# A change to a kernel

A Trainium2 kernel in raw Bass. Each change is traced through the code before it is run; then its result is given, and at the end why.

## The inputs

From the reference program:

~~~python
kernel_name = 'mk_xattn_ffn_d1_seqx_r8_14cac1'
~~~

The reference program's inputs, by name, type and shape:

~~~text
x: float32 [2, 256, 256]
ctx_512: float32 [2, 512, 64]
L0_xattn_Wq: float32 [2048, 256]
L0_xattn_w_kc_q: float32 [16, 128, 192]
L0_xattn_w_kc_kv: float32 [16, 128, 64]
L0_xattn_W_qr: float32 [16, 192, 64]
L0_xattn_W_kr: float32 [16, 64, 64]
L0_xattn_Wo: float32 [256, 2048]
L0_ffn_pweight: float32 [256, 256, 4]
L0_ffn_nweight: float32 [256, 256, 4]
L0_ffn_exps: float32 [4]
L0_ffn_bexps: float32 [4]
L0_ffn_mask_weight: float32 [4]
L0_ffn_scale: float32 [1]
L0_ffn_pbias: float32 [256, 4]
L0_ffn_nbias: float32 [256, 4]
L0_ffn_biasscale: float32 [1]
~~~

## The kernel

This version passes the check below. Lines that stand in the diff are not repeated here, as marked.

~~~python
from contextlib import ExitStack
import concourse.bass as bass
from concourse import mybir
from concourse.alu_op_type import AluOpType as ALU
import numpy as np
B, S, D = 2, 256, 256
L, DC = 512, 64
H, K, CQ, R = 16, 128, 192, 64
NB = 4
P = 128
TT = S // P
T = B * TT
LT = L // P
# ... lines 14 to 26 stand in the diff
    return STEPS * p + STEPS - 1 + b
def xattn_ffn_kernel(nc, x, ctx_512, Wq, w_kc_q, w_kc_kv, W_qr, W_kr, Wo, pweight, nweight, exps, bexps,
                     mask_weight, scale, pbias, nbias, biasscale, rope_cos, rope_sin, out):
    f32 = mybir.dt.float32
    f32r = mybir.dt.float32r
    ACT = mybir.ActivationFunctionType
    AX = mybir.AxisListType.X
    x_dram = x.rearrange("b (t p) d -> p (b t) d", p=P)
    out_dram = out.rearrange("b (t p) d -> p (b t) d", p=P)
    ctx_dram = ctx_512.rearrange("b (t p) d -> p (b t) d", p=P)
# ... lines 37 to 46 stand in the diff
    nb_dram = nbias.rearrange("(t o) n -> o t n", o=P)
    with ExitStack() as stack:
        def sb(name, shape, dt=f32):
            return stack.enter_context(nc.sbuf_tensor(name, shape, dt))
        def bank(name):
            return stack.enter_context(nc.psum_tensor(name, [P, 512], f32))
        def sem(name):
            return stack.enter_context(nc.semaphore(name))
        x_rows = sb("x_rows", [P, T, D])
        ctx_rows = sb("ctx_rows", [P, B * LT, DC])
# ... lines 57 to 67 stand in the diff
        nb = sb("nb", [P, DT, NB])
        bits = sb("bits", [P, 4, NB])
        mask_t = sb("mask_t", [P, NB])
        scales = sb("scales", [P, 2])
        ident = sb("ident", [P, P])
        neg_half = sb("neg_half", [P, T])
        stats = sb("stats", [P, T, 6])
        moments = sb("moments", [P, T, 2])
# ... lines 76 to 87 stand in the diff
        v = sb("v", [P, D])
        m_t = sb("m_t", [P, D])
        m = sb("m", [P, DT, 2 * DC])
        q_hl = sb("q_hl", [P, 2 * B, S], f32r)
        n_all = sb("n_all", [P, NP, D])
        neg_max = sb("neg_max", [P, TILES])
        row_sum = sb("row_sum", [P, TILES])
        row_inv = sb("row_inv", [P, TILES])
        probs = sb("probs", [P, TILES, L])
        probs_t = sb("probs_t", [P, B, LT, 2, S])
        ctx_t = sb("ctx_t", [P, NP, T * P])
        w_ffn = sb("w_ffn", [P, DT, D])
        w_ffn_t = sb("w_ffn_t", [P, DT, D])
        b_raw = sb("b_raw", [P, DT])
        b_col = sb("b_col", [P, DT])
        b_rows = sb("b_rows", [P, D])
        x2 = sb("x2", [P, T, D])
        x2b = sb("x2b", [P, T, D])
        h_t = sb("h_t", [P, 2, D])
        y = sb("y", [P, T, D])
        score_bank = [bank("score0"), bank("score1")]
# ... lines 109 to 115 stand in the diff
        zeros_made = sem("zeros_made")
        rstd_made = sem("rstd_made")
        dve_chain = sem("dve_chain")
        pool_chain = sem("pool_chain")
        act_chain = sem("act_chain")
# ... lines 121 to 129 stand in the diff
        work_made = sem("work_made")
        work_taken = sem("work_taken")
        q_hi_made = sem("q_hi_made")
        scored = sem("scored")
        max_made = sem("max_made")
        exp_made = sem("exp_made")
        inv_made = sem("inv_made")
        inv_seen = sem("inv_seen")
        norm_made = sem("norm_made")
        transposed = sem("transposed")
        probs_taken = sem("probs_taken")
        ctx_made = sem("ctx_made")
        ctx_taken = sem("ctx_taken")
        tanh_made = sem("tanh_made")
        ffn_w_made = sem("ffn_w_made")
        bias_made = sem("bias_made")
        ffn_w_transposed = sem("ffn_w_transposed")
        ffn_w_taken = sem("ffn_w_taken")
        bias_spread = sem("bias_spread")
        bias_taken = sem("bias_taken")
        attn_out = sem("attn_out")
        x2_made = sem("x2_made")
        h_transposed = sem("h_transposed")
        h_taken = sem("h_taken")
        ffn_out = sem("ffn_out")
        x2b_made = sem("x2b_made")
        y_made = sem("y_made")
        stored = sem("stored")
        block = stack.enter_context(nc.Block())
        @block.sync
# ... lines 160 to 195 stand in the diff
            def link(instruction):
                chain[0] += 1
                instruction.then_inc(pool_chain, 1)
                pool.wait_ge(pool_chain, chain[0])
            pool.memset(wkr[:], 0.0).then_inc(zeros_made, 1)
            link(pool.memset(neg_half[:], -0.5))
# ... lines 202 to 209 stand in the diff
                e = probs[:, j, :]
                pool.tensor_scalar(e, e, row_inv[:, j:j + 1], 1.0, ALU.mult, ALU.mult).then_inc(norm_made, 1)
            with pool.Fori(0, NP) as i:
# ... lines 213 to 219 stand in the diff
                    pool.wait_ge(bias_taken, 1)
                pool.wait_ge(x2_made, t + 1)
# ... lines 222 to 230 stand in the diff
                act.dma_start(scales[:, n:n + 1], vec.rearrange("(a n) -> a n", a=1).broadcast_to([P, 1]))\
# ... lines 232 to 243 stand in the diff
                act.wait_ge(work_made, count)
                for h in range(2):
                    last = act.activation(q_hl[0:64, 2 * b + h, :], g[64 * h:64 * h + 64, 0:S], ACT.Copy)
                last.then_inc(q_hi_made, 1)
            def exponentials(t, j):
                act.wait_ge(max_made, t + 1)
                act.activation(probs[:, j, :], score_bank[j % 2][:], ACT.Exp, bias=neg_max[:, j:j + 1],
                               accum_out=row_sum[:, j:j + 1]).then_inc(exp_made, 1)
            def take_transposed(t, j):
                act.wait_ge(transposed, t + 1)
                b, h, tt = j // (2 * TT), j // TT % 2, j % TT
                act.activation(probs_t[:, b, :, h, tt * P:tt * P + P],
                               trans_bank[j % 2][:].rearrange("p (l t) -> p l t", l=LT),
                               ACT.Copy).then_inc(probs_taken, 1)
            def one_pair(i, first=False, last=False):
                for j in range(TILES):
# ... lines 260 to 283 stand in the diff
        @block.vector
        def _(dve):
            chain = [0]
            def link(instruction):
                chain[0] += 1
                instruction.then_inc(dve_chain, 1)
                dve.wait_ge(dve_chain, chain[0])
            def norm_stats(rows, t):
                link(dve.bn_stats(stats[:, t, :], rows[:, t, :]))
                link(dve.bn_aggr(moments[:, t, :], stats[:, t, :]))
            def norm_apply(rows, t, count):
# ... lines 295 to 336 stand in the diff
                for h in range(2):
                    last = dve.tensor_tensor(q_hl[64:128, 2 * b + h, :], g[64 * h:64 * h + 64, 0:S],
                                             q_hl[0:64, 2 * b + h, :].bitcast(f32), ALU.subtract)
                last.then_inc(work_taken, 1)
            def maxima(t, j):
                dve.wait_ge(scored, t + 1)
                dve.tensor_reduce(neg_max[:, j:j + 1], score_bank[j % 2][:], axis=AX, op=ALU.max,
                                  negate=True).then_inc(max_made, 1)
            def inverses(t, j):
                dve.wait_ge(exp_made, t + 1)
                dve.reciprocal(row_inv[:, j:j + 1], row_sum[:, j:j + 1]).then_inc(inv_made, 1)
            def take_ctx(i, b):
                dve.wait_ge(ctx_made, B * i + b + 1)
                dve.tensor_copy(ctx_t[:, bass.ds(i, 1), b * S:b * S + S].rearrange("q a s -> q (a s)"),
                                ctx_bank[:, 0:S]).then_inc(ctx_taken, 1)
            def ffn_weights(j):
                if j == 0:
                    dve.wait_ge(mask_made, 1)
                    link(dve.tensor_scalar(bits[:, 3, :], mask_t[:], 0.5, 0.5, ALU.mult, ALU.add))
                    link(dve.tensor_tensor(bits[:, 3, :], bits[:, 3, :], bits[:, 0, :], ALU.mult))
                    link(dve.tensor_scalar(bits[:, 3, :], bits[:, 3, :], scales[:, 0:1], 0.5, ALU.mult, ALU.mult))
                if j == 1:
                    link(dve.tensor_tensor(pb[:], pb[:], nb[:], ALU.subtract))
                    for t in range(DT):
                        last = dve.tensor_tensor(pb[:, t, :], pb[:, t, :], bits[:, 1, :], ALU.mult)
                    link(last)
                    link(dve.tensor_reduce(b_raw[:], pb[:], axis=AX, op=ALU.add))
                    link(dve.tensor_scalar(b_raw[:], b_raw[:], -1.0, 1.0, ALU.max, ALU.min))
                    link(dve.tensor_scalar(b_raw[:], b_raw[:], LEVELS, ROUND, ALU.mult, ALU.add))
                    link(dve.tensor_scalar(b_raw[:], b_raw[:], -ROUND, 1.0 / LEVELS, ALU.add, ALU.mult))
                    dve.tensor_scalar(b_col[:], b_raw[:], scales[:, 1:2], None, ALU.mult).then_inc(bias_made, 1)
                if j in (3, 5):
                    ot = (j - 3) // 2
                    dve.wait_ge(tanh_made, 2 * ot + 2)
                    link(dve.tensor_tensor(pw[:, ot, :], pw[:, ot, :], nw[:, ot, :], ALU.subtract))
                if j in (4, 6):
                    ot = (j - 4) // 2
                    w_bits = pw[:, ot, :].rearrange("o (i n) -> o i n", n=NB)
                    link(dve.tensor_scalar(w_ffn[:, ot, :], w_bits[:, :, 0], bits[:, 3, 0:1], None, ALU.mult))
                    for n in range(1, NB):
                        last = dve.scalar_tensor_tensor(w_ffn[:, ot, :], w_bits[:, :, n], bits[:, 3, n:n + 1],
                                                        w_ffn[:, ot, :], ALU.mult, ALU.add)
                        if n < NB - 1:
                            link(last)
                    last.then_inc(ffn_w_made, 1)
# ... lines 382 to 473 stand in the diff
                elif n == C_:
                    last = pe.transpose(g[:, 0:P], wkr_c[:, P:2 * P], ident[:])
                elif n == V_:
                    pe.wait_ge(ld_wq, 16 * (p + 1))
                    for h in range(2):
                        last = pe.matmul(g[64 * h:64 * h + 64, 0:D], c[:, h * R:h * R + R], wq[:, h, :],
                                         start=True, stop=True)
                elif n == MT_:
                    last = pe.matmul(g[:, 0:D], wkr_c[:, 0:P], v[:], start=True, stop=True)
                elif n == M_:
                    for t in range(DT):
                        last = pe.transpose(g[:, t * P:t * P + P], m_t[:, t * P:t * P + P], ident[:])
                last.then_inc(work_made, 1)
# ... lines 487 to 493 stand in the diff
                b, h, tt = j // (2 * TT), j // TT % 2, j % TT
                if j % (2 * TT) == 0:
                    pe.wait_ge(work_taken, q_count(i, b))
                pe.wait_ge(exp_made, t - 1)
                q = q_hl[:, 2 * b + h, tt * P:tt * P + P]
                pe.matmul(score_bank[j % 2][:], q, k_hi[:, b, :], start=True, stop=False)
                pe.matmul(score_bank[j % 2][:], q, k_lo[:, b, :], start=False, stop=True).then_inc(scored, 1)
            def transpose_probs(t, j, fresh=False):
                pe.wait_ge(norm_made, t + 1)
                if not fresh:
                    pe.wait_ge(probs_taken, t - 1)
                for lt in range(LT):
                    last = pe.transpose(trans_bank[j % 2][:, lt * P:lt * P + P],
                                        probs[:, j, lt * P:lt * P + P], ident[:])
                last.then_inc(transposed, 1)
            def contexts(i, b, fresh=False):
                pe.wait_ge(probs_taken, TILES * i + 2 * TT * (b + 1))
                if not fresh:
                    pe.wait_ge(ctx_taken, B * i + b)
                for lt in range(LT):
                    for h in range(2):
                        last = pe.matmul(ctx_bank[64 * h:64 * h + 64, 0:S],
                                         kv[:, b * LT + lt, h * DC:h * DC + DC], probs_t[:, b, lt, h, :],
                                         start=(lt == 0), stop=(lt == LT - 1))
                last.then_inc(ctx_made, 1)
# ... lines 519 to 541 stand in the diff
                        contexts(i, 0, fresh=first)
            def scores_first(j):
                if j == 0:
                    pe.wait_ge(work_taken, q_count(0, 0))
# ... lines 546 to 610 stand in the diff
def rope_tables():
    f = np.float32
    inv_freq = f(1.0) / np.power(10000.0, np.arange(0, DC, 2) / DC).astype(f)
    angle = np.arange(L, dtype=f)[:, None] * inv_freq[None, :]
    sin = np.repeat(np.sin(angle), 2, axis=-1)
    cos = np.repeat(np.cos(angle), 2, axis=-1)
    sin[:, :DC // 2] = -sin[:, :DC // 2]
    return cos.astype(f), sin.astype(f)
def kernel(**inputs):
    import concourse.bacc as _bacc
    from concourse.bass_utils import run_bass_kernel_spmd as _run
    nc = _bacc.Bacc("TRN2", target_bir_lowering=False, num_devices=1)
    cos, sin = rope_tables()
    given = [(name, np.ascontiguousarray(inputs[name])) for name in _INS] + [("rope_cos", cos), ("rope_sin", sin)]
    arrays, args = {}, []
    for name, a in given:
        arrays[f"in_{name}_dram"] = a
        args.append(nc.dram_tensor(f"in_{name}_dram", a.shape, mybir.dt.from_np(a.dtype), kind="ExternalInput").ap())
    args.append(nc.dram_tensor("out_0_dram", (B, S, D), mybir.dt.float32, kind="ExternalOutput").ap())
    xattn_ffn_kernel(nc, *args)
    r = _run(nc, [arrays], core_ids=[0])
    return r.results[0]["out_0_dram"]
~~~

## The check

Each version is built for the chip and then run in the instruction-level simulator with its race detector on. The run must end, and the outputs must be finite and agree with the reference within bounds. A version can fail by a data race, a semaphore race, a deadlock, NaN or inf, wrong values, a read of memory that it has not written, or a refusal by the build. The simulator fills memory that was never written with NaN and refuses most reads of bytes that still belong to an earlier tile.

## Change 1, to the kernel above

~~~diff
--- before.py
+++ after.py
@@ -14,13 +14,15 @@
 DT = D // P
 NP = H // 2
 QH = CQ // 2
+BK = 32
 TILES = B * 2 * TT
 LAG = 3
 EPS = 1e-5
 LEVELS = float(2 ** NB - 1)
 ROUND = 1.5 * 2.0 ** 23
-Q1, WKT_, WOT_, CT_, N_, C_, V_, MT_, M_, Q0 = range(10)
-STEPS = 10
+Q1, CT_, C_, V_, MT_, M_, N_, Q0 = range(8)
+STEPS = 8
+SLOT_OF = {CT_: 1, C_: 2, V_: 3, MT_: 4, M_: 5, N_: 5, Q0: 6}
 def step_count(p, n):
     return STEPS * p + n
 def q_count(p, b):
@@ -37,10 +39,10 @@
     cos_dram = rope_cos.rearrange("(t p) d -> p t d", p=P)
     sin_dram = rope_sin.rearrange("(t p) d -> p t d", p=P)
     wq_dram = Wq.rearrange("(h k) d -> k h d", k=K)
-    wk_dram = w_kc_q.rearrange("h k q -> k h q")
+    wk_dram = w_kc_q.rearrange("h (i r) (s j c) -> j r s (h i) c", r=BK, s=2, c=BK)
     wkv_dram = w_kc_kv.rearrange("h k d -> k h d")
-    wqr_dram = W_qr.rearrange("h (q s) r -> q h (s r)", s=2)
-    wo_dram = Wo.rearrange("(t o) k -> o t k", o=P)
+    wqr_dram = W_qr.rearrange("h (s q) r -> q (h s) r", s=2)
+    wo_dram = Wo.rearrange("(i r) (h j c) -> j r h i c", r=BK, j=K // BK, c=BK)
     pw_dram = pweight.rearrange("(t o) i n -> o t (i n)", o=P)
     nw_dram = nweight.rearrange("(t o) i n -> o t (i n)", o=P)
     pb_dram = pbias.rearrange("(t o) n -> o t n", o=P)
@@ -57,11 +59,11 @@
         cos = sb("cos", [P, LT, DC])
         sin = sb("sin", [P, LT, DC])
         wq = sb("wq", [P, 2, D])
-        wk = sb("wk", [P, 2, CQ])
+        wk = sb("wk", [QH, 2, 2 * K])
         wkv = sb("wkv", [P, 2, DC])
-        wqr = sb("wqr", [QH, 2, 2 * R])
+        wqr = sb("wqr", [QH, 4, R])
         wkr = sb("wkr", [P, P])
-        wo = sb("wo", [P, DT, 2 * K])
+        wo = sb("wo", [P, 2, D])
         pw = sb("pw", [P, DT, D * NB])
         nw = sb("nw", [P, DT, D * NB])
         pb = sb("pb", [P, DT, NB])
@@ -76,12 +78,12 @@
         var_eps = sb("var_eps", [P, T])
         rstd = sb("rstd", [P, T])
         xn = sb("xn", [P, T, D])
-        hq_t = sb("hq_t", [P, DT, T * P])
+        hq_t = sb("hq_t", [P, B, DT, S])
         rot = sb("rot", [P, B * LT, DC])
         kv = sb("kv", [P, B * LT, 2 * DC])
         k_hi = sb("k_hi", [P, B, L], f32r)
         k_lo = sb("k_lo", [P, B, L], f32r)
-        wk_t = sb("wk_t", [QH, 4, K])
+        wk_t = sb("wk_t", [QH, 2, 2 * K])
         wo_t = sb("wo_t", [P, 2, D])
         wkr_c = sb("wkr_c", [P, 2 * P])
         c = sb("c", [P, 2 * R])
@@ -109,7 +111,8 @@
         trans_bank = [bank("trans0"), bank("trans1")]
         ctx_bank = bank("ctxb")
         work = [bank("work0"), bank("work1")]
-        ld_x, ld_ctx, ld_rope, ld_small, ld_ffn = (sem("ld_" + s) for s in ("x", "ctx", "rope", "small", "ffn"))
+        ld_rope, ld_small, ld_ffn = (sem("ld_" + s) for s in ("rope", "small", "ffn"))
+        ld_x, ld_ctx = ([sem(f"ld_{s}{b}") for b in range(B)] for s in ("x", "ctx"))
         ld_wq, ld_wk, ld_wkv, ld_wqr, ld_wkr, ld_wo = (
             sem("ld_" + s) for s in ("wq", "wk", "wkv", "wqr", "wkr", "wo"))
         ident_made = sem("ident_made")
@@ -121,9 +124,11 @@
         mask_made = sem("mask_made")
         var_made = sem("var_made")
         xn_made = sem("xn_made")
+        wk_turned = sem("wk_turned")
+        wo_turned = sem("wo_turned")
         hq_transposed = sem("hq_transposed")
         hq_taken = sem("hq_taken")
-        kv_made = sem("kv_made")
+        kv_made = [sem(f"kv_made{b}") for b in range(B)]
         k_transposed = sem("k_transposed")
         k_hi_made = sem("k_hi_made")
         k_taken = sem("k_taken")
@@ -160,36 +165,76 @@
         def _(sp):
             def pair_of(dram, p):
                 return dram[:, bass.ds(2 * p, 2), :]
-            def load_pair(p, first=False):
-                def free(n):
-                    if not first:
-                        sp.wait_ge(work_made, step_count(p - 1, n))
-                free(WKT_)
-                sp.dma_start(wk[:], pair_of(wk_dram, p)).then_inc(ld_wk, 16)
-                free(WOT_)
-                sp.dma_start(wo[:], wo_dram[:, :, bass.ds(2 * K * p, 2 * K)]).then_inc(ld_wo, 16)
-                free(CT_)
-                sp.dma_start(wqr[:], pair_of(wqr_dram, p)).then_inc(ld_wqr, 16)
+            def load_keys_side(p, first=False):
+                if not first:
+                    sp.wait_ge(wk_turned, p)
+                for j in range(QH // BK):
+                    sp.dma_start(wk[j * BK:j * BK + BK, :, :].rearrange("r s (i c) -> r s i c", c=BK),
+                                 wk_dram[j, :, :, bass.ds(8 * p, 8), :]).then_inc(ld_wk, 16)
+                if not first:
+                    sp.wait_ge(work_made, step_count(p - 1, CT_))
+                sp.dma_start(wqr[:], wqr_dram[:, bass.ds(4 * p, 4), :]).then_inc(ld_wqr, 16)
                 if first:
                     sp.wait_ge(zeros_made, 1)
                 for h in range(2):
                     sp.dma_start(wkr[64 * h:64 * h + 64, 64 * h:64 * h + 64],
                                  W_kr[bass.ds(2 * p + h, 1), :, :].rearrange("h d r -> (h d) r"))\
                       .then_inc(ld_wkr, 16)
-                free(N_)
+            def load_rest(p, first=False):
+                if not first:
+                    sp.wait_ge(wo_turned, p)
+                for j in range(K // BK):
+                    for h in range(2):
+                        sp.dma_start(wo[j * BK:j * BK + BK, h, :].rearrange("r (i c) -> r i c", c=BK),
+                                     wo_dram[j, :, bass.ds(2 * p + h, 1), :, :].rearrange("r h i c -> r (h i) c"))\
+                          .then_inc(ld_wo, 16)
+                if not first:
+                    sp.wait_ge(work_made, step_count(p - 1, V_))
+                sp.dma_start(wq[:], pair_of(wq_dram, p)).then_inc(ld_wq, 16)
+                if not first:
+                    sp.wait_ge(work_made, step_count(p - 1, N_))
                 sp.dma_start(wkv[:], pair_of(wkv_dram, p)).then_inc(ld_wkv, 16)
-                free(V_)
-                sp.dma_start(wq[:], pair_of(wq_dram, p)).then_inc(ld_wq, 16)
-            sp.dma_start(x_rows[:], x_dram).then_inc(ld_x, 16)
-            load_pair(0, first=True)
+            load_keys_side(0, first=True)
+            for b in range(B):
+                sp.dma_start(x_rows[:, b * TT:b * TT + TT, :], x_dram[:, b * TT:b * TT + TT, :])\
+                  .then_inc(ld_x[b], 16)
+            load_rest(0, first=True)
             sp.dma_start(pw[:], pw_dram).then_inc(ld_ffn, 16)
             sp.dma_start(nw[:], nw_dram).then_inc(ld_ffn, 16)
             with sp.Fori(1, NP) as p:
-                load_pair(p)
+                load_keys_side(p)
+                load_rest(p)
             for t in range(T):
                 sp.wait_ge(y_made, t + 1)
                 sp.dma_start(out_dram[:, t, :], y[:, t, :]).then_inc(stored, 16)
             sp.wait_ge(stored, 16 * T)
+        def projected(t):
+            return work[t // TT][:, t % TT * D:t % TT * D + D]
+        def step_target(p, n):
+            g = work[n % 2]
+            return {
+                CT_: (wkr_c[:], g[:, 0:2 * P]),
+                C_: (c[:], g[:, 0:P]),
+                V_: (v[:], g[:, 0:D]),
+                MT_: (m_t[:], g[:, 0:D]),
+                M_: (m[:].rearrange("q t d -> q (t d)"), g[:, 0:D]),
+                N_: (n_all[:, bass.ds(p, 1), :].rearrange("q a d -> q (a d)"), g[:, 0:D]),
+            }[n]
+        def rope(eng, b, sem_of, count):
+            half = DC // 2
+            rows = slice(b * LT, b * LT + LT)
+            def chained(instruction):
+                count[0] += 1
+                instruction.then_inc(sem_of, 1)
+                eng.wait_ge(sem_of, count[0])
+            eng.wait_ge(ld_ctx[b], 16)
+            eng.tensor_tensor(rot[:, rows, 0:half], ctx_rows[:, rows, half:DC], sin[:, :, 0:half], ALU.mult)
+            chained(eng.tensor_tensor(rot[:, rows, half:DC], ctx_rows[:, rows, 0:half], sin[:, :, half:DC], ALU.mult))
+            chained(eng.tensor_tensor(ctx_rows[:, rows, :], ctx_rows[:, rows, :], cos[:], ALU.mult))
+            for side in range(2):
+                last = eng.tensor_tensor(kv[:, rows, side * DC:side * DC + DC], ctx_rows[:, rows, :],
+                                         rot[:, rows, :], ALU.add)
+            last.then_inc(kv_made[b], 1)
         @block.gpsimd
         def _(pool):
             chain = [0]
@@ -202,8 +247,12 @@
             link(pool.memset(ident[:], 0.0))
             pool.affine_select(out=ident[:], in_=ident[:], compare_op=ALU.not_equal, fill=1.0, base=0,
                                pattern=[[-1, P]], channel_multiplier=1).then_inc(ident_made, 1)
-            pool.wait_ge(var_made, 1)
-            pool.tensor_tensor(rstd[:], var_eps[:], neg_half[:], ALU.pow).then_inc(rstd_made, 1)
+            for b in range(B):
+                pool.wait_ge(var_made, b + 1)
+                pool.tensor_tensor(rstd[:, b * TT:b * TT + TT], var_eps[:, b * TT:b * TT + TT],
+                                   neg_half[:, 0:TT], ALU.pow).then_inc(rstd_made, 1)
+            pool.wait_ge(ld_rope, 32)
+            rope(pool, 1, pool_chain, chain)
             def normalise(t, j):
                 pool.wait_ge(inv_made, t + 1)
                 pool.sem_inc(inv_seen, 1)
@@ -213,7 +262,7 @@
                 for j in range(TILES):
                     normalise(TILES * i + j, j)
             for t in range(T):
-                pool.wait_ge(var_made, t + 2)
+                pool.wait_ge(var_made, B + t + 1)
                 pool.tensor_tensor(rstd[:, t:t + 1], var_eps[:, t:t + 1], neg_half[:, t:t + 1],
                                    ALU.pow).then_inc(rstd_made, 1)
                 if t == 0:
@@ -222,9 +271,10 @@
                 pool.tensor_tensor(x2b[:, t, :], x2[:, t, :], b_rows[:], ALU.add).then_inc(x2b_made, 1)
         @block.scalar
         def _(act):
-            act.dma_start(ctx_rows[:], ctx_dram).then_inc(ld_ctx, 16)
+            act.dma_start(ctx_rows[:, 0:LT, :], ctx_dram[:, 0:LT, :]).then_inc(ld_ctx[0], 16)
             act.dma_start(cos[:], cos_dram).then_inc(ld_rope, 16)
             act.dma_start(sin[:], sin_dram).then_inc(ld_rope, 16)
+            act.dma_start(ctx_rows[:, LT:2 * LT, :], ctx_dram[:, LT:2 * LT, :]).then_inc(ld_ctx[1], 16)
             for n, vec in enumerate((exps, bexps, mask_weight)):
                 act.dma_start(bits[:, n, :], vec.rearrange("(a n) -> a n", a=1).broadcast_to([P, NB])).then_inc(ld_small, 16)
             for n, vec in enumerate((scale, biasscale)):
@@ -232,12 +282,15 @@
                    .then_inc(ld_small, 16)
             act.dma_start(pb[:], pb_dram).then_inc(ld_small, 16)
             act.dma_start(nb[:], nb_dram).then_inc(ld_small, 16)
-            act.wait_ge(ld_small, 16 * 7)
-            act.activation(mask_t[:], bits[:, 2, :], ACT.Tanh, scale=0.5).then_inc(mask_made, 1)
-            for n in range(DT):
-                act.wait_ge(hq_transposed, n + 1)
-                act.activation(hq_t[:, n, :], score_bank[n][:], ACT.Copy).then_inc(hq_taken, 1)
-            for b in range(B):
+            def take_step(n):
+                act.wait_ge(work_made, step_count(0, n))
+                to, what = step_target(0, n)
+                act.activation(to, what, ACT.Copy).then_inc(work_taken, 1)
+            def take_hq(b):
+                act.wait_ge(hq_transposed, b + 1)
+                act.activation(hq_t[:, b, :, :].rearrange("p t s -> p (t s)"), score_bank[b][:], ACT.Copy)\
+                   .then_inc(hq_taken, 1)
+            def k_high(b):
                 act.wait_ge(k_transposed, b + 1)
                 act.activation(k_hi[:, b, :], trans_bank[b][:], ACT.Copy).then_inc(k_hi_made, 1)
             def q_high(count, b, g):
@@ -260,24 +313,39 @@
                     exponentials(TILES * i + j, j)
                     if j == 0:
                         q_high(q_count(i, 1), 1, work[Q1 % 2])
-                    if j == 6 and not last:
+                    if j == SLOT_OF[Q0] and not last:
                         q_high(q_count(i + 1, 0), 0, work[Q0 % 2])
                     if j >= LAG or not first:
                         take_transposed(TILES * i + j - LAG, (j - LAG) % TILES)
+                    if first and j == 2:
+                        k_high(1)
+                    if last and j == 0:
+                        act.wait_ge(ld_small, 16 * 7)
+                        act.activation(mask_t[:], bits[:, 2, :], ACT.Tanh, scale=0.5).then_inc(mask_made, 1)
                     if last and 1 <= j <= 4:
                         if j == 1:
                             act.wait_ge(ld_ffn, 32)
                         w, ot = (pw, nw)[(j - 1) % 2], (j - 1) // 2
                         act.activation(w[:, ot, :], w[:, ot, :], ACT.Tanh, scale=0.5).then_inc(tanh_made, 1)
+            take_step(CT_)
+            k_high(0)
+            take_step(C_)
+            take_hq(0)
+            for n in (V_, MT_, M_):
+                take_step(n)
+            take_hq(1)
+            take_step(N_)
             q_high(q_count(0, 0), 0, work[Q0 % 2])
             one_pair(0, first=True)
             with act.Fori(1, NP - 1) as i:
                 one_pair(i)
             one_pair(NP - 1, last=True)
-            for j in range(TILES - LAG, TILES):
+            take_transposed(TILES * NP - 3, TILES - 3)
+            act.wait_ge(ffn_w_transposed, 1)
+            act.activation(w_ffn_t[:].rearrange("p t d -> p (t d)"), score_bank[0][:], ACT.Copy)\
+               .then_inc(ffn_w_taken, 1)
+            for j in (TILES - 2, TILES - 1):
                 take_transposed(TILES * (NP - 1) + j, j)
-            act.wait_ge(ffn_w_transposed, 1)
-            act.activation(w_ffn_t[:].rearrange("p t d -> p (t d)"), work[0][:], ACT.Copy).then_inc(ffn_w_taken, 1)
             for t in range(T):
                 act.wait_ge(h_transposed, t + 1)
                 act.activation(h_t[:, t % 2, :], trans_bank[t % 2][:, 0:D], ACT.Copy).then_inc(h_taken, 1)
@@ -295,42 +363,34 @@
                 dve.wait_ge(rstd_made, count)
                 dve.tensor_scalar(xn[:, t, :], rows[:, t, :], moments[:, t, 0:1], rstd[:, t:t + 1],
                                   ALU.subtract, ALU.mult).then_inc(xn_made, 1)
-            dve.wait_ge(ld_x, 16)
-            for t in range(T):
-                norm_stats(x_rows, t)
-            dve.tensor_scalar(var_eps[:], moments[:, :, 1], EPS, None, ALU.add).then_inc(var_made, 1)
-            dve.wait_ge(ld_ctx, 16)
-            dve.wait_ge(ld_rope, 32)
-            half = DC // 2
-            for b in range(B):
-                rows = slice(b * LT, b * LT + LT)
-                dve.tensor_tensor(rot[:, rows, 0:half], ctx_rows[:, rows, half:DC], sin[:, :, 0:half], ALU.mult)
-                link(dve.tensor_tensor(rot[:, rows, half:DC], ctx_rows[:, rows, 0:half], sin[:, :, half:DC],
-                                       ALU.mult))
-                link(dve.tensor_tensor(ctx_rows[:, rows, :], ctx_rows[:, rows, :], cos[:], ALU.mult))
-                for side in range(2):
-                    last = dve.tensor_tensor(kv[:, rows, side * DC:side * DC + DC], ctx_rows[:, rows, :],
-                                             rot[:, rows, :], ALU.add)
-                last.then_inc(kv_made, 1)
-            for t in range(T):
-                norm_apply(x_rows, t, 1)
-            for b in range(B):
+            def turn_wk(p):
+                dve.wait_ge(ld_wk, 16 * (QH // BK) * (p + 1))
+                dve.transpose(wk_t[:], wk[:]).then_inc(wk_turned, 1)
+            def turn_wo(p):
+                dve.wait_ge(ld_wo, 16 * 2 * (K // BK) * (p + 1))
+                dve.transpose(wo_t[:], wo[:]).then_inc(wo_turned, 1)
+            def first_stats(b):
+                dve.wait_ge(ld_x[b], 16)
+                for t in range(b * TT, b * TT + TT):
+                    norm_stats(x_rows, t)
+                dve.tensor_scalar(var_eps[:, b * TT:b * TT + TT], moments[:, b * TT:b * TT + TT, 1], EPS, None,
+                                  ALU.add).then_inc(var_made, 1)
+            def k_low(b):
                 dve.wait_ge(k_hi_made, b + 1)
                 dve.tensor_tensor(k_lo[:, b, :], trans_bank[b][:], k_hi[:, b, :].bitcast(f32),
                                   ALU.subtract).then_inc(k_taken, 1)
+            turn_wk(0)
+            first_stats(0)
+            dve.wait_ge(ld_rope, 32)
+            rope(dve, 0, dve_chain, chain)
+            first_stats(1)
+            for t in range(T):
+                norm_apply(x_rows, t, t // TT + 1)
+            turn_wo(0)
+            k_low(0)
             def take_step(p, n):
-                g = work[n % 2]
                 dve.wait_ge(work_made, step_count(p, n))
-                to, what = {
-                    WKT_: (wk_t[:].rearrange("q s k -> q (s k)"), g[0:QH, :]),
-                    WOT_: (wo_t[:].rearrange("k h d -> k (h d)"), g[:]),
-                    CT_: (wkr_c[:], g[:, 0:2 * P]),
-                    N_: (n_all[:, bass.ds(p, 1), :].rearrange("q a d -> q (a d)"), g[:, 0:D]),
-                    C_: (c[:], g[:, 0:P]),
-                    V_: (v[:], g[:, 0:D]),
-                    MT_: (m_t[:], g[:, 0:D]),
-                    M_: (m[:].rearrange("q t d -> q (t d)"), g[:, 0:D]),
-                }[n]
+                to, what = step_target(p, n)
                 dve.tensor_copy(to, what).then_inc(work_taken, 1)
             def q_low(p, b, g):
                 dve.wait_ge(q_hi_made, 2 * p + b + 1)
@@ -382,92 +442,90 @@
             def one_pair(i, first=False, last=False):
                 for j in range(TILES):
                     maxima(TILES * i + j, j)
+                    if j >= 1 or not first:
+                        inverses(TILES * i + j - 1, (j - 1) % TILES)
                     if j == 0:
                         q_low(i, 1, work[Q1 % 2])
+                    if first and j == 2:
+                        k_low(1)
                     if not last:
-                        if j in (1, 2):
-                            take_step(i + 1, (WOT_, N_)[j - 1])
-                        if j == 6:
+                        if j == 0:
+                            turn_wk(i + 1)
+                        if j == 4:
+                            turn_wo(i + 1)
+                        for n in range(CT_, Q0):
+                            if SLOT_OF[n] == j:
+                                take_step(i + 1, n)
+                        if j == SLOT_OF[Q0]:
                             q_low(i + 1, 0, work[Q0 % 2])
-                    if j >= 1 or not first:
-                        inverses(TILES * i + j - 1, (j - 1) % TILES)
-                    if not last and j < 6:
-                        take_step(i + 1, (WKT_, CT_, C_, V_, MT_, M_)[j])
                     if j == LAG and not first:
                         take_ctx(i - 1, 1)
                     if j == 4 + LAG:
                         take_ctx(i, 0)
                     if last:
                         ffn_weights(j)
-            for n in range(WKT_, Q0):
-                take_step(0, n)
             q_low(0, 0, work[Q0 % 2])
             one_pair(0, first=True)
             with dve.Fori(1, NP - 1) as i:
                 one_pair(i)
             one_pair(NP - 1, last=True)
             inverses(TILES * NP - 1, TILES - 1)
-            dve.wait_ge(bias_spread, 1)
-            dve.tensor_copy(b_rows[:], work[1][:, 0:D]).then_inc(bias_taken, 1)
-            take_ctx(NP - 1, 1)
             def residual(t):
                 dve.wait_ge(attn_out, t + 1)
-                dve.tensor_tensor(x2[:, t, :], score_bank[t % 2][:, 0:D], x_rows[:, t, :], ALU.add)\
+                dve.tensor_tensor(x2[:, t, :], projected(t), x_rows[:, t, :], ALU.add)\
                    .then_inc(x2_made, 1)
                 dve.wait_ge(x2_made, t + 1)
                 norm_stats(x2, t)
                 dve.tensor_scalar(var_eps[:, t:t + 1], moments[:, t, 1:2], EPS, None, ALU.add)\
                    .then_inc(var_made, 1)
-                norm_apply(x2, t, t + 2)
+                norm_apply(x2, t, B + t + 1)
             def finish(t):
                 dve.wait_ge(ffn_out, t + 1)
                 dve.wait_ge(x2b_made, t + 1)
-                dve.tensor_tensor(y[:, t, :], work[t % 2][:, 0:D], x2b[:, t, :], ALU.add).then_inc(y_made, 1)
+                dve.tensor_tensor(y[:, t, :], score_bank[t % 2][:, 0:D], x2b[:, t, :], ALU.add).then_inc(y_made, 1)
             residual(0)
+            residual(1)
+            dve.wait_ge(bias_spread, 1)
+            dve.tensor_copy(b_rows[:], score_bank[1][:, 0:D]).then_inc(bias_taken, 1)
+            take_ctx(NP - 1, 1)
+            finish(0)
+            residual(2)
+            residual(3)
             for t in range(1, T):
-                residual(t)
-                finish(t - 1)
-            finish(T - 1)
+                finish(t)
         @block.tensor
         def _(pe):
             pe.wait_ge(ident_made, 1)
-            for b in range(B):
-                pe.wait_ge(kv_made, b + 1)
+            def transpose_keys(b):
+                pe.wait_ge(kv_made[b], 1)
                 for lt in range(LT):
                     last = pe.transpose(trans_bank[b][:, lt * P:lt * P + P], kv[:, b * LT + lt, :], ident[:])
                 last.then_inc(k_transposed, 1)
-            pe.wait_ge(xn_made, T)
-            for n in range(DT):
-                for t in range(T):
-                    last = pe.transpose(score_bank[n][:, t * P:t * P + P], xn[:, t, n * P:n * P + P], ident[:])
+            def transpose_input(b):
+                pe.wait_ge(xn_made, TT * (b + 1))
+                for n in range(DT):
+                    for t in range(TT):
+                        last = pe.transpose(score_bank[b][:, n * S + t * P:n * S + t * P + P],
+                                            xn[:, b * TT + t, n * P:n * P + P], ident[:])
                 last.then_inc(hq_transposed, 1)
             def prepare(p, n, first=False):
                 g = work[n % 2]
-                needs_last = n in (V_, MT_, M_)
-                if not (first and n < 3) or needs_last:
-                    pe.wait_ge(work_taken, step_count(p, n) - (1 if needs_last else 2))
-                if n == WKT_:
-                    pe.wait_ge(ld_wk, 16 * (p + 1))
-                    for h in range(2):
-                        for s in range(2):
-                            last = pe.transpose(g[0:QH, (2 * h + s) * K:(2 * h + s + 1) * K], wk[:, h, s::2],
-                                                ident[:])
-                elif n == WOT_:
-                    pe.wait_ge(ld_wo, 16 * (p + 1))
-                    for h in range(2):
-                        for t in range(DT):
-                            last = pe.transpose(g[:, h * D + t * P:h * D + t * P + P], wo[:, t, h * K:h * K + K],
-                                                ident[:])
-                elif n == CT_:
+                if n in (C_, V_, MT_, M_):
+                    pe.wait_ge(work_taken, step_count(p, n) - 1)
+                elif not first or n >= 3:
+                    pe.wait_ge(work_taken, step_count(p, n) - 2)
+                if n == CT_:
                     pe.wait_ge(ld_wkr, 32 * (p + 1))
                     pe.transpose(g[:, 0:P], wkr[:], ident[:])
                     pe.wait_ge(ld_wqr, 16 * (p + 1))
+                    pe.wait_ge(wk_turned, p + 1)
                     for s in range(2):
                         for h in range(2):
-                            last = pe.matmul(g[64 * h:64 * h + 64, P:P + K], wqr[:, h, s * R:s * R + R],
-                                             wk_t[:, 2 * h + s, :], start=(s == 0), stop=(s == 1))
+                            last = pe.matmul(g[64 * h:64 * h + 64, P:P + K], wqr[:, 2 * h + s, :],
+                                             wk_t[:, s, h * K:h * K + K], start=(s == 0), stop=(s == 1))
                 elif n == N_:
                     pe.wait_ge(ld_wkv, 16 * (p + 1))
+                    pe.wait_ge(wo_turned, p + 1)
                     for h in range(2):
                         last = pe.matmul(g[64 * h:64 * h + 64, 0:D], wkv[:, h, :], wo_t[:, h, :],
                                          start=True, stop=True)
@@ -487,7 +545,7 @@
             def queries(p, b, n):
                 pe.wait_ge(work_taken, q_count(p, b) - 1)
                 for t in range(DT):
-                    last = pe.matmul(work[n % 2][:, 0:S], m[:, t, :], hq_t[:, t, b * S:b * S + S],
+                    last = pe.matmul(work[n % 2][:, 0:S], m[:, t, :], hq_t[:, b, t, :],
                                      start=(t == 0), stop=(t == DT - 1))
                 last.then_inc(work_made, 1)
             def scores(i, t, j):
@@ -519,23 +577,29 @@
             def one_pair(i, first=False, last=False):
                 for j in range(TILES):
                     t = TILES * i + j
-                    if first and j == 0:
-                        pe.wait_ge(k_taken, B)
+                    if first and j in (0, 2 * TT):
+                        pe.wait_ge(k_taken, j // (2 * TT) + 1)
                     if first and j < 2:
                         scores_first(j)
                     else:
                         scores(i, t, j)
                     if j == 0:
                         queries(i, 1, Q1)
+                    if first and j == 2:
+                        transpose_keys(1)
                     if not last:
-                        if j in (1, 2):
-                            prepare(i + 1, (WOT_, N_)[j - 1])
-                        if j == 6:
-                            queries(i + 1, 0, Q0)
+                        for n in range(CT_, Q0):
+                            if SLOT_OF[n] == j:
+                                prepare(i + 1, n)
                     if j >= LAG or not first:
                         transpose_probs(t - LAG, (j - LAG) % TILES, fresh=first and j < LAG + 2)
-                    if not last and j < 6:
-                        prepare(i + 1, (WKT_, CT_, C_, V_, MT_, M_)[j])
+                    if not last and j == SLOT_OF[Q0]:
+                        queries(i + 1, 0, Q0)
+                    if last and j >= 1:
+                        if j == 1:
+                            pe.wait_ge(work_taken, q_count(i, 1))
+                        for t_q in range(T):
+                            project(t_q, j - 1)
                     if j == LAG and not first:
                         contexts(i - 1, 1)
                     if j == 4 + LAG:
@@ -546,65 +610,71 @@
                 q = q_hl[:, 0, j * P:j * P + P]
                 pe.matmul(score_bank[j][:], q, k_hi[:, 0, :], start=True, stop=False)
                 pe.matmul(score_bank[j][:], q, k_lo[:, 0, :], start=False, stop=True).then_inc(scored, 1)
-            for n in range(WKT_, Q0):
+            def project(t, p):
+                last = pe.matmul(projected(t), ctx_t[:, p, t * P:t * P + P], n_all[:, p, :],
+                                 start=(p == 0 and t % TT == 0), stop=(p == NP - 1), skip_group_check=True)
+                if p == NP - 1:
+                    last.then_inc(attn_out, 1)
+            prepare(0, CT_, first=True)
+            transpose_keys(0)
+            prepare(0, C_, first=True)
+            transpose_input(0)
+            for n in (V_, MT_, M_):
                 prepare(0, n, first=True)
-            pe.wait_ge(hq_taken, DT)
+            transpose_input(1)
+            prepare(0, N_, first=True)
+            pe.wait_ge(hq_taken, 1)
             queries(0, 0, Q0)
             one_pair(0, first=True)
             with pe.Fori(1, NP - 1) as i:
                 one_pair(i)
             one_pair(NP - 1, last=True)
-            for j in range(TILES - LAG, TILES - 1):
-                transpose_probs(TILES * (NP - 1) + j, j)
-            pe.wait_ge(ffn_w_made, DT)
-            pe.wait_ge(work_taken, q_count(NP - 1, 1))
-            for it in range(DT):
-                for ot in range(DT):
-                    last = pe.transpose(work[0][:, it * D + ot * P:it * D + ot * P + P],
-                                        w_ffn[:, ot, it * P:it * P + P], ident[:])
-            last.then_inc(ffn_w_transposed, 1)
-            pe.wait_ge(bias_made, 1)
-            for ot in range(DT):
-                last = pe.matmul(work[1][:, ot * P:ot * P + P], b_col[:, ot:ot + 1].broadcast_to([P, P]), ident[:],
-                                 start=True, stop=True)
-            last.then_inc(bias_spread, 1)
-            transpose_probs(TILES * NP - 1, TILES - 1)
-            def project(t):
-                if t >= 2:
-                    pe.wait_ge(x2_made, t - 1)
-                for p in range(NP):
-                    last = pe.matmul(score_bank[t % 2][:, 0:D], ctx_t[:, p, t * P:t * P + P], n_all[:, p, :],
-                                     start=(p == 0), stop=(p == NP - 1))
-                last.then_inc(attn_out, 1)
-            def ffn(t):
+            def transpose_hidden(t):
                 pe.wait_ge(xn_made, T + t + 1)
-                if t == 0:
-                    pe.wait_ge(probs_taken, TILES * NP)
                 if t >= 2:
                     pe.wait_ge(h_taken, t - 1)
                 for n in range(DT):
                     last = pe.transpose(trans_bank[t % 2][:, n * P:n * P + P], xn[:, t, n * P:n * P + P], ident[:])
                 last.then_inc(h_transposed, 1)
+            def ffn(t):
                 pe.wait_ge(h_taken, t + 1)
-                if t == 0:
-                    pe.wait_ge(ffn_w_taken, 1)
-                    pe.wait_ge(bias_taken, 1)
                 if t >= 2:
                     pe.wait_ge(y_made, t - 1)
                 for n in range(DT):
-                    last = pe.matmul(work[t % 2][:, 0:D], h_t[:, t % 2, n * P:n * P + P], w_ffn_t[:, n, :],
+                    last = pe.matmul(score_bank[t % 2][:, 0:D], h_t[:, t % 2, n * P:n * P + P], w_ffn_t[:, n, :],
                                      start=(n == 0), stop=(n == DT - 1))
                 last.then_inc(ffn_out, 1)
+            transpose_probs(TILES * NP - 3, TILES - 3)
             pe.wait_ge(ctx_taken, B * NP - 1)
-            project(0)
+            for t in range(TT):
+                project(t, NP - 1)
+            pe.wait_ge(ffn_w_made, DT)
+            pe.wait_ge(exp_made, TILES * NP)
+            for it in range(DT):
+                for ot in range(DT):
+                    last = pe.transpose(score_bank[0][:, it * D + ot * P:it * D + ot * P + P],
+                                        w_ffn[:, ot, it * P:it * P + P], ident[:])
+            last.then_inc(ffn_w_transposed, 1)
+            transpose_probs(TILES * NP - 2, TILES - 2)
+            pe.wait_ge(bias_made, 1)
+            for ot in range(DT):
+                last = pe.matmul(score_bank[1][:, ot * P:ot * P + P], b_col[:, ot:ot + 1].broadcast_to([P, P]),
+                                 ident[:], start=True, stop=True)
+            last.then_inc(bias_spread, 1)
+            transpose_probs(TILES * NP - 1, TILES - 1)
             contexts(NP - 1, 1)
-            project(1)
+            for t in range(TT):
+                transpose_hidden(t)
+            pe.wait_ge(ffn_w_taken, 1)
+            ffn(0)
             pe.wait_ge(ctx_taken, B * NP)
-            for t in range(2, T):
-                ffn(t - 2)
-                project(t)
-            ffn(T - 2)
-            ffn(T - 1)
+            for t in range(TT, T):
+                project(t, NP - 1)
+            pe.wait_ge(bias_taken, 1)
+            ffn(1)
+            for t in range(TT, T):
+                transpose_hidden(t)
+                ffn(t)
 _INS = ["x", "ctx_512", "L0_xattn_Wq", "L0_xattn_w_kc_q", "L0_xattn_w_kc_kv", "L0_xattn_W_qr", "L0_xattn_W_kr",
         "L0_xattn_Wo", "L0_ffn_pweight", "L0_ffn_nweight", "L0_ffn_exps", "L0_ffn_bexps", "L0_ffn_mask_weight",
         "L0_ffn_scale", "L0_ffn_pbias", "L0_ffn_nbias", "L0_ffn_biasscale"]
~~~

### Trace

1. The hunks in order.
   - Constants: BK=32; steps become Q1=0, CT=1, C=2, V=3, MT=4, M=5, N=6, Q0=7; STEPS=8; SLOT_OF is new.
   - DRAM views and tiles: wk, wqr, wo, hq_t and wk_t are reshaped.
   - Semaphores: ld_x, ld_ctx and kv_made become lists; wk_turned and wo_turned are new.
   - SP: block loads for wk (3 DMAs) and wo (8 DMAs), with new gates.
   - Helpers: projected, step_target and rope.
   - Pool: rstd per batch, rope(1), and the tail waits `B + t + 1`.
   - ACT: pair 0's take_step, take_hq, k_high, and a reordered tail.
   - DVE: 32x32 transposes, split statistics, new slots, and a reordered tail.
   - PE: keys and inputs per batch, projection inside the last pair over work[0] and work[1], and a reordered tail.

2. Are the turned weights laid out correctly? wk[32j+r, s, 128h+32i+c] receives W[h, 32i+r, 96s+32j+c]. The Trainium skill's VectorE page says that DVE transposes each 32x32 block independently. So wk_t[32j+c, s, 128h+32i+r] is W[h, k, q] with q = 96s+q'. wqr uses the same `(s q)` split and index 2h+s, so the sum over s matches. For wo, wo_t[32j+c, h, 32i+r] = Wo[32i+r, 128h+32j+c], which is [k, h, d] as step N reads it. The layouts agree.

3. Do the load counts fit? ld_wk is 48 per pair and `16 * (QH // BK) * (p + 1)` is 48(p+1). ld_wo is 4*2*16=128 per pair, against 128(p+1). The next wk load waits for wk_turned >= p, so two pairs never share the count in flight. wq waits for V, wkv for N, and wqr and wkr for CT, each of which is the step that reads it. These close.

4. Step counts: q_count(p,0)=8p+7 and q_count(p,1)=8p+8. CT of pair p waits for work_taken >= 8p-1, which is Q0 of the previous pair, the last user of work[1]. N waits for 8p+4, which is MT, the last user of work[0]. C, V, MT and M wait for all earlier steps. For p=0, CT needs no wait. Pair 0 is taken by ACT and q_low comes from DVE after q_hi_made, so the increments of work_taken are ordered.

5. queries(0,1) reads hq_t[:, 1], but PE waits only for `hq_taken, 1`. Is it covered? It also waits for work_taken >= 7, which needs q_low(0,0), hence q_hi_made, hence ACT past take_hq(1). ScalarE is strict FIFO, so the read is ordered.

6. trans_bank[1] in the first pair: transpose_keys(1) comes at j=2, and probs tile 1 goes there at j=4. PE waits for `k_taken` >= 2 at j=4 before that. The Pool rope on batch 1 writes rows 4 to 7 of rot, ctx_rows and kv, while DVE writes rows 0 to 3. Its chain waits for each dependent product, and every operand is in SBUF, so Pool may touch it.

7. A middle pair i: DVE turns wk at j=0, CT follows at j=1, C at 2, V at 3, MT at 4 with turn_wo, M and N at 5, and Q0 at 6. PE's C at j=2 waits for CT taken by DVE at j=1. Q0 waits for 8(i+1)+6, reached at DVE's j=5. SP needs only turns and steps of pair i for these loads. There is no cycle in the loop.

8. Projection in the last pair: at j=7 PE reads ctx_t[:, 6]. take_ctx(6,1) is at DVE's j=3, and scores(7) waits for exp_made >= 62, which follows DVE's maxima at j=5. That is ordered. For accumulation, t=0 starts work[0] and t=1 does not. By the PSUM page of the Trainium skill, the first start clears the bank's bits and the later group overwrites its own columns, so the sums are right.

9. Last terms: project(0,7) raises attn_out to 1 and project(1,7) follows on work[0], columns 256:512. DVE's residual(0) waits only for attn_out >= 1 and reads work[0], columns 0:256. Nothing orders the two, and they share one bank and its quadrants. The PSUM page calls that a collision even at disjoint columns. It is possible, depending on when DVE arrives after inverses(63). The pair t=2, t=3 on work[1] has the same shape.

10. The tail on DVE runs `residual(0)`, `residual(1)`, then `dve.wait_ge(bias_spread, 1)` and the copy with `.then_inc(bias_taken, 1)`. What does residual(1) need? It ends in `norm_apply(x2, t, B + t + 1)`, which waits for rstd_made >= 4.

11. Who raises rstd_made? The Pool setup gives 2. In the Pool tail, t=0 waits for var_made >= 3, issues the pow, and raises it to 3. Then `if t == 0:` leads to `pool.wait_ge(bias_taken, 1)`, and next to x2_made and the x2b add. The increment to 4 belongs to t=1, behind that wait in Pool's program.

12. Can bias_taken rise any other way? Its only printed increment is the DVE copy after residual(1). Pool holds at t=0 for bias_taken, and DVE holds in residual(1) for rstd_made=4. Each waits for the other. Before the change, the copy stood ahead of residual(0), which kept this open.

13. The rest of the tail: PE can finish the bias spread, but DVE never reads it. take_ctx(7,1) is also behind the blocked point, so PE stops at ctx_taken >= 16. No timing escapes this.

14. Weighing: the cycle between DVE and Pool is met on every schedule. The bank conflict of step 9 depends on timing at t=0, and its second case lies beyond the blocked point. The forecast is that the run does not end, with a bank conflict report as the lesser possibility.

Verdict before the run: it deadlocks (chance of passing: 2 in 100).

### Result

The version failed with a data race.

~~~text
PsumBankConflict: PSUM bank conflict (core 0): DVE READ(work0) and the earlier PE WRITE(work0) both use PSUM bank 5, partitions 0-31, and nothing orders them: the earlier instruction is PE instruction #678 and engine DVE is only synchronized with PE instructions through #677.
Prior Instruction I-1334 :  PE Matmult out=[dt.float32@work0_set+256:[[512, 128], [1, 256]]] in=[dt.float32@n_all_set+1792:[[2048, 128], [1, 256]], dt.float32@ctx_t_set+3712:[[4096, 128], [1, 128]]] start_tensor_calc=False stop_tensor_calc=True tile_size=(128, 128) tile_position=(0, 0)  update:S[attn_out]++1
Current Instruction I-808 : DVE TensorTensor wait:S[attn_out]>=1 out=[dt.float32@x2_set:[[1024, 128], [1, 256]]] in=[dt.float32@work0_set:[[512, 128], [1, 256]], dt.float32@x_rows_set:[[1024, 128], [1, 256]]] op=AluOpType.add  update:S[x2_made]++1
~~~

## Trying a fix

Step 9: DVE I-808 reads work0 columns 0:256 after attn_out>=1, through PE #677; PE I-1334, #678, writes columns 256:512 of bank 5. DVE must wait for both projections of each bank. Steps 10 to 12 hold a second fault: the bias copy must precede residual(1).

~~~diff
--- before.py
+++ after.py
@@ -472,5 +472,5 @@
             inverses(TILES * NP - 1, TILES - 1)
             def residual(t):
-                dve.wait_ge(attn_out, t + 1)
+                dve.wait_ge(attn_out, t // TT * TT + TT)
                 dve.tensor_tensor(x2[:, t, :], projected(t), x_rows[:, t, :], ALU.add)\
                    .then_inc(x2_made, 1)
@@ -485,7 +485,7 @@
                 dve.tensor_tensor(y[:, t, :], score_bank[t % 2][:, 0:D], x2b[:, t, :], ALU.add).then_inc(y_made, 1)
             residual(0)
-            residual(1)
             dve.wait_ge(bias_spread, 1)
             dve.tensor_copy(b_rows[:], score_bank[1][:, 0:D]).then_inc(bias_taken, 1)
+            residual(1)
             take_ctx(NP - 1, 1)
             finish(0)
~~~

The thresholds become 2, 2, 4, 4, so each work bank is complete before DVE reads it, and PE raises each count without needing a residual of that bank. The bias copy needs nothing from residual(1), so Pool can pass t=0 and raise rstd_made to 4. PE then gets ctx_taken 16 and the tail drains. A later conflict or semaphore race that the first stop hid is the remaining risk, and it looks small. Chance of passing: 86 in 100.

The patched version passed the check.

The pass shows that both cures together leave no fault that the check sees; neither hunk was run alone, nor the patched version on a chip. The higher counts order both writes of each work bank before its reads, which is a cure and no more order than the bank needs. The moved copy opens the cycle but gives up part of an overlap: `residual(1)` now follows `bias_spread`. Pool's `bias_taken` wait, moved below the second pow together with the first `x2b` add that reads `b_rows`, was the other place to mend; so the copy did not have to precede `residual(1)`, as the try says.

## Why change 1 failed

The rule that decides the case is in the PSUM page of the Trainium skill: engines must be ordered by bank and quadrant, not by address, so disjoint columns do not help. Before the change, `project` used `score_bank[t % 2]`, so neighbouring tiles had separate banks, and reuse waited for `x2_made`.

The second fault has its own rule: a wait must not stand, in one engine's program, ahead of an increment that the other engine needs before it can supply the count. The old order had the bias copy ahead of `residual(0)`.

A chip can be harmed: the PSUM page gives an error status and mostly wrong read data when the accesses overlap. Whether they overlap here depends on timing and was not run.

The trace in hindsight. Step 9 found the exact pair, but step 14 ranked it below the deadlock because it "depends on timing". The checker asks whether a wait orders the accesses, and none does. It also comes first in DVE's program: the read opens `residual(0)`, while the block sits at the end of `residual(1)`.

The deadlock of steps 10 to 12 holds on the printed code, but the failing run stopped before it, so no run showed it. The patched version lacks it, and lacks the second case on work[1].

Step 13 is false in saying that PE stops at ctx_taken >= 16. `transpose_hidden(1)` comes earlier and waits for xn_made >= 6, which the blocked `residual(1)` would supply.

To carry over. When a change packs two accumulated tiles into the same quadrants of one PSUM bank, check that a wait orders the other engine's read of the first with every write of the second: the read comes after the write, or the write waits for the read. When ranking two faults, place an unordered pair of accesses that both precede the blocked waits in program order ahead of the deadlock.
